# A change to a kernel

A Trainium2 kernel in Tile for eight cores. Each change is traced through the code before it is run; then its result is given, and at the end why.

## The inputs

From the reference program:

~~~python
kernel_name = 'mk_prb_d1_jaxref_r2_8f5806'
_drawn_inputs = setup_float32
def setup_float32(seed: int=0):
    np.random.seed(seed)
    _w = jnp.asarray
    def _L0_attn_setup():
        import jax, jax.numpy as jnp
        import numpy as np
        D_MODEL = 512
        N_HEADS = 64
        D_HEAD = D_MODEL // N_HEADS
        B = 2
        S = 1024
        def _xavier(key, fan):
            lim = np.sqrt(6.0 / (2 * fan)).astype(np.float32)
            return jax.random.uniform(key, (fan, fan), dtype=jnp.float32, minval=-lim, maxval=lim)
        key = jax.random.key(0)
        ks = jax.random.split(key, 9)
        blim = 1.0 / np.sqrt(D_MODEL)
        def bias(k):
            return jax.random.uniform(k, (D_MODEL,), dtype=jnp.float32, minval=-blim, maxval=blim)
        return {'x': jax.random.normal(ks[0], (B, S, D_MODEL), dtype=jnp.float32), 'Wq': _xavier(ks[1], D_MODEL), 'bq': bias(ks[2]), 'Wk': _xavier(ks[3], D_MODEL), 'bk': bias(ks[4]), 'Wv': _xavier(ks[5], D_MODEL), 'bv': bias(ks[6]), 'Wo': _xavier(ks[7], D_MODEL), 'bo': jnp.zeros((D_MODEL,), dtype=jnp.float32), 'beta': jnp.zeros((1,), dtype=jnp.float32)}
    _L0_attn_in = _L0_attn_setup()
    def _L0_ffn_setup():
        import jax, jax.numpy as jnp
        import numpy as np
        FP8_MAX = 448.0
        key = jax.random.key(0)
        k_x, k_w, k_b = jax.random.split(key, 3)
        B, S, IN, OUT = (4, 4096, 512, 512)
        x = jax.random.normal(k_x, (B, S, IN), dtype=jnp.float32)
        w_fp32 = jax.random.normal(k_w, (OUT, IN), dtype=jnp.float32)
        weight_fp8 = w_fp32.astype(jnp.float8_e4m3fn).astype(jnp.float32)
        bias = jax.random.normal(k_b, (OUT,), dtype=jnp.float32)
        input_scale = jnp.ones((1,), dtype=jnp.float32)
        weight_scale = jnp.ones((1,), dtype=jnp.float32)
        return {'x': x, 'weight_fp8': weight_fp8, 'bias': bias, 'input_scale': input_scale, 'weight_scale': weight_scale}
    _L0_ffn_in = _L0_ffn_setup()
    _d = {'L0_attn_x': _L0_attn_in['x'], 'L0_attn_Wq': _L0_attn_in['Wq'], 'L0_attn_bq': _L0_attn_in['bq'], 'L0_attn_Wk': _L0_attn_in['Wk'], 'L0_attn_bk': _L0_attn_in['bk'], 'L0_attn_Wv': _L0_attn_in['Wv'], 'L0_attn_bv': _L0_attn_in['bv'], 'L0_attn_Wo': _L0_attn_in['Wo'], 'L0_attn_bo': _L0_attn_in['bo'], 'L0_attn_beta': _L0_attn_in['beta'], 'L0_ffn_weight_fp8': _L0_ffn_in['weight_fp8'], 'L0_ffn_bias': _L0_ffn_in['bias'], 'L0_ffn_input_scale': _L0_ffn_in['input_scale'], 'L0_ffn_weight_scale': _L0_ffn_in['weight_scale']}
    _x0 = _d['L0_attn_x']
    _d['L0_attn_x'] = jax.random.normal(jax.random.fold_in(jax.random.key(0), 1), (4, 2048, 512), dtype=_x0.dtype)
    del _x0
    return _d
def setup_float32(seed=0):
    import zlib
    import numpy as np
    out = dict(_drawn_inputs(seed))
    spreads = {'L0_attn_bo': (0.0, 0.8)}
    factors = {'L0_attn_Wq': 8.0,
     'L0_attn_bq': 24.819,
     'L0_attn_Wk': 8.0,
     'L0_attn_bk': 27.858,
     'L0_attn_Wv': 8.0,
     'L0_attn_bv': 8.0,
     'L0_attn_Wo': 8.0}
    for name, (base, spread) in spreads.items():
        noise = np.random.default_rng([zlib.crc32(name.encode()), seed]).standard_normal(out[name].shape)
        drawn = base * np.exp(spread * noise) if base else spread * noise
        out[name] = jnp.asarray(drawn.astype(out[name].dtype))
    for name, factor in factors.items():
        out[name] = (out[name] * factor).astype(out[name].dtype)
    return out
def setup_inputs():
    return {k: jnp.asarray(v).astype(jnp.bfloat16) for k, v in setup_float32(0).items()}
~~~

## The kernel

This version passes the check below.

~~~python
import ml_dtypes
import numpy as np
import concourse.bass as bass
from concourse import mybir
from concourse.libnrt import (
    PhysicalAddress,
    get_dma_mask_from_physical,
    logical_to_physical_core_id,
)
BF = mybir.dt.bfloat16
F32 = mybir.dt.float32
OP = mybir.AluOpType
AF = mybir.ActivationFunctionType
ET = mybir.EngineType
AX = mybir.AxisListType
U16 = mybir.dt.uint16
def input_shard_spec():
    return {"L0_attn_x": (("core_a", "core_b"), "hbm", None)}
def _consts():
    p = np.arange(128)
    t = np.zeros((128, 820), np.float32)
    head = (p[:, None] // 8) % 4
    t[:, 0:4] = head == np.arange(4)[None]
    t[:, 4:148] = (p[:, None] // 8) == (np.arange(144) // 9)[None]
    t[:, 148:180] = np.arange(32)[None] >= (p[:, None] % 32)
    t[:, 180:308] = np.eye(128)
    t[:, 308:820] = -1.0 * ((p[:, None] % 64) == (np.arange(512) // 8)[None])
    return t.astype(ml_dtypes.bfloat16)
def _peer(arm, rank):
    core = arm.logical - arm.logical % 8 + rank
    phys = logical_to_physical_core_id(core, arm.node_id_4)
    pa = PhysicalAddress.from_phys(phys, node_id=arm.node_id_4)
    return pa, get_dma_mask_from_physical(arm.pa.phys, pa.phys)
def _mask_between(arm, src, dst):
    base = arm.logical - arm.logical % 8
    s = logical_to_physical_core_id(base + src, arm.node_id_4)
    d = logical_to_physical_core_id(base + dst, arm.node_id_4)
    return get_dma_mask_from_physical(s, d)
def kernel(tc, ins, outs):
    from contextlib import ExitStack
    nc = tc.nc
    x = ins["L0_attn_x"]
    W = {n: ins["L0_attn_W" + n] for n in "qkvo"}
    W["f"] = ins["L0_ffn_weight_fp8"]
    out = outs[0]
    NB = 8
    V, A, G, PE = nc.vector, nc.scalar, nc.gpsimd, nc.tensor
    def bc(ap, shape):
        return ap.broadcast_to(shape)
    es = ExitStack()
    with es:
        P1 = es.enter_context(tc.tile_pool(name="p1", bufs=1))
        Q2 = es.enter_context(tc.tile_pool(name="q2", bufs=2))
        PT = es.enter_context(tc.tile_pool(name="pt", bufs=1, space=bass.MemoryType.PSUM))
        PW = es.enter_context(tc.tile_pool(name="pw", bufs=1, space=bass.MemoryType.PSUM))
        PX = es.enter_context(tc.tile_pool(name="px", bufs=1, space=bass.MemoryType.PSUM))
        PS = es.enter_context(tc.tile_pool(name="ps", bufs=3, space=bass.MemoryType.PSUM))
        PO = es.enter_context(tc.tile_pool(name="po", bufs=1, space=bass.MemoryType.PSUM))
        K2 = es.enter_context(tc.tile_pool(name="k2", bufs=2))
        K3 = es.enter_context(tc.tile_pool(name="k3", bufs=3))
        ph1 = ExitStack()
        R1 = ph1.enter_context(tc.tile_pool(name="r1", bufs=1))
        R2 = ph1.enter_context(tc.tile_pool(name="r2", bufs=2))
        R3 = ph1.enter_context(tc.tile_pool(name="r3", bufs=3))
        es.enter_context(tc.manual_schedule())
        x_sb = P1.tile([128, NB, 512], BF, name="x_sb")
        xr = x.rearrange("o (b p) d -> p (o b) d", p=128)
        WT = {n: P1.tile([128, 4, 512], BF, name="wt_" + n) for n in "kqvfo"}
        def load_x(eng, b, n):
            eng.dma_start(x_sb[:, b : b + n, :], xr[:, b : b + n, :])
        def load_w(n):
            nc.sync.dma_start_transpose(WT[n][:], W[n][:, :])
        table = nc.inline_tensor(_consts(), name="ctab")
        cst = P1.tile([128, 820], BF, name="cst")
        def load_cst(eng, c0, c1):
            eng.dma_start(cst[:, c0:c1], table[:, c0:c1])
        load_x(nc.sync, 0, 1)
        load_w("k")
        load_x(A, 1, 1)
        load_cst(G, 180, 308)
        load_w("q")
        load_cst(nc.sync, 308, 820)
        load_cst(nc.sync, 0, 180)
        load_x(nc.sync, 4, 2)
        load_x(nc.sync, 6, 2)
        load_w("v")
        mask4 = P1.tile([128, 4], F32, name="mask4")
        smask = cst[:, 4:148]
        causal = cst[:, 148:180]
        ident = cst[:, 180:308]
        headneg = cst[:, 308:820]
        warm = P1.tile([128, 1], F32, name="warm")
        ones = P1.tile([1, 128], BF, name="ones")
        mhalf = P1.tile([128, 2], F32, name="mhalf")
        zero = P1.tile([128, 512], BF, name="zero")
        V.memset(warm[:], 0.0)
        V.memset(zero[:], 0.0)
        V.memset(ones[:], 1.0)
        V.memset(mhalf[:], -0.5)
        first = P1.tile([1, 128], BF, name="first")
        V.memset(first[:], 0.0)
        V.memset(first[:, 0:1], -1.0)
        A.activation(warm[:], warm[:], AF.Exp)
        load_x(A, 2, 2)
        idle = PW.tile([128, 512], F32, name="w")
        def spin(n, idle=idle):
            for _ in range(n):
                PE.matmul(idle[:], zero[:, 0:128], zero[:], start=True, stop=True)
        rows = R1.tile([1, 3, 512], BF, name="rows")
        for i, n in enumerate("kqv"):
            G.dma_start(rows[:, i, :], ins["L0_attn_b" + n][:].unsqueeze(0))
        scal = P1.tile([128, 4], BF, name="scal")
        for i, n in enumerate(("L0_attn_beta", "L0_ffn_input_scale", "L0_ffn_weight_scale")):
            G.dma_start(scal[:, i : i + 1], ins[n][:].unsqueeze(0).broadcast_to([128, 1]))
        be = P1.tile([128, 1], F32, name="be")
        sw = P1.tile([128, 1], F32, name="sw")
        rin = P1.tile([128, 1], F32, name="rin")
        rbc = R1.tile([128, 2, 512], BF, name="rbc")
        crow = P1.tile([128, 512], F32, name="crow")
        vbd = [P1.tile([128, 2, 4, 4, 144], BF, name=f"vbd{i}") for i in range(2)]
        carry = P1.tile([128, 4, 72], BF, name="carry")
        csend = P1.tile([128, 4, 72], BF, name="csend")
        out_sb = x_sb
        mv = P1.tile([128, NB, 2], F32, name="mv")
        st6 = P1.tile([128, NB, 6], F32, name="st6")
        pk = P1.tile([128, NB, 2], F32, name="pk")
        pky = P1.tile([128, NB, 2], F32, name="pky")
        vep = P1.tile([128, NB], F32, name="vep")
        MAG = float(1.5 * 2 ** 14)
        xnT, xqT, qT, kT, xns, xqs = {}, {}, {}, {}, {}, {}
        def stats(b):
            V.bn_stats(st6[:, b, :], x_sb[:, b, :])
            V.bn_aggr(mv[:, b, :], st6[:, b, :])
        def scales(b):
            bs = slice(b, b + 2)
            V.tensor_scalar(vep[:, bs], mv[:, bs, 1], 1e-5, None, OP.add)
            G.tensor_tensor(pk[:, bs, 0], vep[:, bs], mhalf[:], OP.pow)
        def offsets_g(b):
            bs = slice(b, b + 2)
            G.tensor_tensor(pk[:, bs, 1], mv[:, bs, 0], pk[:, bs, 0], OP.mult)
            G.tensor_scalar(pk[:, bs, 1], pk[:, bs, 1], -1.0, None, OP.mult)
        def center(b):
            A.activation(xns[b // 2][:, b % 2, :], x_sb[:, b, :], AF.Identity, bias=pk[:, b, 1:2], scale=pk[:, b, 0:1])
            G.memset(xns[b // 2][:, b % 2, 0:1], 1.0)
        def quick(b):
            xn = xns[b // 2][:, b % 2, :]
            V.tensor_scalar(xn, x_sb[:, b, :], mv[:, b, 0:1], pk[:, b, 0:1], OP.subtract, OP.mult)
            V.memset(xn[:, 0:1], 1.0)
        def new_xn(pr):
            xns[pr] = R2.tile([128, 2, 512], BF, name="xn")
            xnT[pr] = R3.tile([128, 2, 4, 128], BF, name="xnT")
        def flip_xn(pr):
            nc.sync.dma_start_transpose(xnT[pr][:].rearrange("p b k t -> p (b k) t"), xns[pr][:].rearrange("p b d -> p (b d)"))
        ys = {}
        def quant(b):
            if b % 2 == 0:
                ys[b // 2] = R2.tile([128, 2, 512], F32, name="y")
            A.activation(ys[b // 2][:, b % 2, :], x_sb[:, b, :], AF.Identity, bias=pky[:, b, 1:2], scale=pky[:, b, 0:1])
        def quant_steps():
            for pr in range(4):
                xqs[pr] = R2.tile([128, 2, 512], BF, name="xq")
                xq = xqs[pr][:].rearrange("p b d -> p (b d)")
                hi = ys[pr][:].rearrange("p b d -> p (b d)").bitcast(U16).rearrange("p (n two) -> p n two", two=2)[:, :, 1]
                V.tensor_scalar(xq.bitcast(U16), hi, 8.0, None, OP.add)
                yield
                V.tensor_scalar(xq.bitcast(U16), xq.bitcast(U16), 0xFFF0, None, OP.bitwise_and)
                yield
                V.tensor_scalar(xq, xq, MAG, MAG, OP.add, OP.subtract)
                yield
                V.tensor_scalar(xq, xq, 448.0, -448.0, OP.min, OP.max)
                flip_to(xqT, xqs, "xqT", pr, (0, 1))
                yield
        steps = quant_steps()
        def requant(n):
            for _ in range(n):
                next(steps)
        acc = PO.tile([128, 2, 512], F32, name="o")
        acx = PX.tile([128, 512], F32, name="x")
        wbs, fps = {}, {"k": acx[:], "q": acc[:, 1, :], "v": acc[:, 0, :]}
        def fold_row(n):
            PE.matmul(fps[n], ones[:], WT[n][0:1, 0, :], start=True, stop=True, skip_group_check=True)
            wbs[n] = R2.tile([128, 512], BF, name="wb")
            A.copy(wbs[n][:], fps[n])
        def fold_bias(i, n):
            PE.matmul(fps[n], first[:], rows[:, i, :], start=False, stop=True, skip_group_check=True)
        def fold_sub(n):
            for k in range(1, 4):
                V.tensor_tensor(WT[n][:, k, :], WT[n][:, k, :], wbs[n][:], OP.subtract)
            V.tensor_tensor(WT[n][:, 0, :], WT[n][:, 0, :], fps[n], OP.subtract)
        v_sb = P1.tile([128, NB, 4, 16, 9], BF, name="v_sb")
        sall = P1.tile([128, NB, 4, 2, 72], BF, name="sall")
        run = acc[:, 0, 0:288].rearrange("p (g e) -> p g e", e=72)
        loc = acc[:, 1, 0:288].rearrange("p (g e) -> p g e", e=72)
        late = []
        kx, qx, kps, qps, ms, mTs, zs = {}, {}, {}, {}, {}, {}, {}
        def proj(n, b):
            ps = PS.tile([128, 512], F32, name="s")
            for k in (1, 2, 3, 0):
                PE.matmul(ps[:], xnT[b // 2][:, b % 2, k, :], WT[n][:, k, :], start=(k == 1), stop=(k == 0), skip_group_check=True)
            return ps
        def peak_k(b):
            ms[b] = K3.tile([128, 128], BF, name="m")
            V.tensor_reduce(ms[b][:, 0:64], kps[b][:].rearrange("p (h d) -> p h d", d=8), AX.X, OP.max)
        def peak_q(b):
            V.tensor_reduce(ms[b][:, 64:128], qps[b][:].rearrange("p (h d) -> p h d", d=8), AX.X, OP.max)
        def turn(b):
            mps = PT.tile([128, 128], BF, name="t")
            PE.transpose(mps[:], ms[b][:], ident)
            mTs[b] = K3.tile([128, 128], BF, name="mT")
            A.copy(mTs[b][:], mps[:])
        kq, kqT = {}, {}
        def KX(b):
            return kq[b][:, 0, :] if b >= NB - 2 else kx[b // 2][:, b % 2, :]
        def QX(b):
            return kq[b][:, 1, :] if b >= NB - 2 else qx[b // 2][:, b % 2, :]
        def KT(b):
            return kqT[b][:, 0, :, :] if b >= NB - 2 else kT[b // 2][:, b % 2, :, :]
        def QT(b):
            return kqT[b][:, 1, :, :] if b >= NB - 2 else qT[b // 2][:, b % 2, :, :]
        def expo(b):
            pr, j = b // 2, b % 2
            if b >= NB - 2:
                kq[b] = P1.tile([128, 2, 512], BF, name=f"kq{b}")
            elif j == 0:
                kx[pr] = K3.tile([128, 2, 512], BF, name="kx")
                qx[pr] = K2.tile([128, 2, 512], BF, name="qx")
            PE.matmul(kps[b][:], mTs[b][0:64, :], headneg[0:64, :], start=False, stop=True, skip_group_check=True)
            PE.matmul(qps[b][:], mTs[b][64:128, :], headneg[64:128, :], start=False, stop=True, skip_group_check=True)
            A.activation(KX(b), kps[b][:], AF.Exp, scale=be[:])
        def expo_q(b):
            A.activation(QX(b), qps[b][:], AF.Exp, scale=be[:])
        def sums(b):
            k3 = KX(b).rearrange("p (h d) -> p h d", d=8)
            if b == NB - 1:
                zs[b] = K2.tile([128, 16, 4], F32, name="z1")
                V.tensor_reduce(zs[b][:].rearrange("p a h -> p (a h)"), k3, AX.X, OP.add)
                return
            z4 = K2.tile([128, 64, 4], F32, name="z4")
            z2 = K2.tile([128, 64, 2], F32, name="z2")
            zs[b] = K2.tile([128, 16, 4], F32, name="z1")
            G.tensor_tensor(z4[:], k3[:, :, 0:4], k3[:, :, 4:8], OP.add)
            G.tensor_tensor(z2[:], z4[:, :, 0:2], z4[:, :, 2:4], OP.add)
            G.tensor_tensor(zs[b][:].rearrange("p a h -> p (a h)"), z2[:, :, 0], z2[:, :, 1], OP.add)
        def invert(b):
            with nc.allow_low_precision(reason="one weight per key, in numerator and denominator alike"):
                V.reciprocal(v_sb[:, b, :, :, 8], zs[b][:].rearrange("p a h -> p h a"))
        vps = {}
        def project_v(b, ks):
            if ks[0] == 1:
                vps[b] = PW.tile([128, 64, 8], F32, name="w")
            for k in ks:
                PE.matmul(vps[b][:].rearrange("p (h a) d -> p h a d", h=4), xnT[b // 2][:, b % 2, k, :], WT["v"][:, k, :].rearrange("p (a h d) -> p h a d", h=4, d=8), start=(k == 1), stop=(k == 0))
        def values(b):
            vv = v_sb[:, b, :, :, :].rearrange("p h a e -> p (h a) e")
            V.tensor_tensor(vv[:, :, 0:8], vps[b][:], bc(vv[:, :, 8:9], [128, 64, 8]), OP.mult)
        def states(b, js):
            for j in js:
                n = 64 * j + 64
                for g in range(4):
                    for u in range(2):
                        a = 4 * g + 2 * u
                        rr = slice(64 * u, 64 * u + 64)
                        dst = (run if j else late[0] if b == NB - 1 else loc)[rr, g, :]
                        st = g == 0 and (b == 0 or j == 0)
                        PE.matmul(dst.rearrange("p (i h e) -> p i h e", i=2, h=4), KX(b)[0:n, 32 * a : 32 * a + 64], v_sb[0:n, b, :, a : a + 2, :].rearrange("p h i e -> p i h e"), start=st, stop=True, skip_group_check=True)
        def keep_run(b):
            A.copy(sall[:, b + 1, :, 1, :] if b < NB - 1 else csend[:], run)
        def keep(b):
            A.copy(sall[:, b, :, 0, :], late[0] if b == NB - 1 else loc)
        def flip_to(d, s, nm, pr, js):
            if 0 in js:
                d[pr] = P1.tile([128, 2, 4, 128], BF, name=f"{nm}{pr}")
            sl = slice(js[0], js[-1] + 1)
            nc.sync.dma_start_transpose(d[pr][:, sl, :, :].rearrange("p b k t -> p (b k) t"), s[pr][:, sl, :].rearrange("p b d -> p (b d)"))
        def flip(b):
            pr, j = b // 2, b % 2
            if b >= NB - 2:
                kqT[b] = P1.tile([128, 2, 4, 128], BF, name=f"kqT{b}")
                nc.sync.dma_start_transpose(kqT[b][:].rearrange("p b k t -> p (b k) t"), kq[b][:].rearrange("p b d -> p (b d)"))
                return
            if j == 0:
                return
            js = (0, 1)
            flip_to(kT, kx, "kT", pr, js)
            flip_to(qT, qx, "qT", pr, js)
        PD = es.enter_context(tc.tile_pool(name="pd", bufs=1, space=bass.MemoryType.DRAM))
        vd = [PD.tile([256, 576], BF, name=f"vd{i}") for i in range(4)]
        def drain(pr):
            nc.sync.dma_start(vd[pr][:].rearrange("(b p) f -> p b f", p=128), v_sb[:, 2 * pr : 2 * pr + 2, :, :, :].rearrange("p b h a e -> p b (h a e)"))
        def fill(pr):
            t = vbd[pr % 2]
            for h in range(4):
                nc.sync.dma_start(
                    t[32 * h : 32 * h + 32, :, :, h, :].rearrange("p b j f -> p (b j) f"),
                    vd[pr][:].rearrange("(q s) (h f) -> h s q f", s=32, f=144)[h],
                )
        pts, kbds = {}, {}
        def widen(b, hs, eng=V):
            pr, pj = b // 2, b % 2
            if b not in kbds:
                kbds[b] = Q2.tile([128, 16, 4, 32], BF, name="kbd")
            for h in hs:
                src = KT(b).rearrange("p g (j s) -> p (g j) s", s=32)
                if eng is A:
                    A.activation(kbds[b][:, :, h, :], src, AF.Copy, scale=mask4[:, h : h + 1])
                else:
                    eng.tensor_scalar(kbds[b][:, :, h, :], src, mask4[:, h : h + 1], None, OP.mult)
        tops = {}
        def extend(eng, b):
            eng.tensor_tensor(sall[:, b, :, 1, :], sall[:, b, :, 1, :], carry[:], OP.add)
            eng.tensor_tensor(sall[:, b, :, 0, :], sall[:, b, :, 0, :], sall[:, b, :, 1, :], OP.add)
        def tidy(b):
            tops[b] = Q2.tile([128, 8, 2, 72], BF, name="top")
            f = sall[:, b, :, :, :].rearrange("p g j e -> p (g j) e")
            V.tensor_tensor(tops[b][:], bc(f.unsqueeze(2), [128, 8, 2, 72]), bc(smask.rearrange("p (u e) -> p u e", u=2).unsqueeze(1), [128, 8, 2, 72]), OP.mult)
        def scores(b, half, spare=False):
            pr, pj = b // 2, b % 2
            if half == 0:
                pts[b] = [Q2.tile([128, 4, 192], BF, name=f"pt{i}") for i in range(4)]
            sc = [PS.tile([128, 2, 192], F32, name="s") if i < 3 else PX.tile([128, 2, 192], F32, name="x") for i in range(4) if not (spare and i == 2)]
            if spare:
                sc.insert(2, PT.tile([128, 2, 192], F32, name="t"))
            for g in range(2 * half, 2 * half + 2):
                for j in range(4):
                    c0 = 96 * (j // 2) + 64 * (j % 2)
                    nq = 64 - 32 * (j % 2)
                    for i in range(4):
                        rr = slice(32 * i, 32 * i + 32)
                        PE.matmul(sc[i][:, g % 2, c0 : c0 + nq], kbds[b][rr, 4 * g + j, :, :].rearrange("p h s -> p (h s)"), QT(b)[rr, g, 32 * j : 32 * j + nq], start=True, stop=True)
            return sc
        def pour(b, sc, i, half, eng=A):
            dst = pts[b][i][:, 2 * half : 2 * half + 2, :]
            if eng is A:
                A.copy(dst, sc[i][:])
            else:
                eng.tensor_copy(dst, sc[i][:])
        def gate(b, i, g0, g1, eng):
            d = pts[b][i][:, g0:g1, :].rearrange("p g (r c s) -> p (g r) c s", r=2, c=3)[:, :, 0:3:2, :]
            m = bc(causal.unsqueeze(1).unsqueeze(1), [128, 2 * (g1 - g0), 2, 32])
            eng.tensor_tensor(d, d, m, OP.mult)
        def local(b, ob, first):
            pr, pj = b // 2, b % 2
            for w in range(2):
                for i in range(4):
                    for g in range(4):
                        a = 4 * g + i
                        for r in range(2):
                            j = 2 * r + w
                            c0, nq = 96 * r + 64 * w, 64 - 32 * w
                            PE.matmul(ob[32 * j : 32 * j + nq, g // 2, 144 * (g % 2) + 36 * i : 144 * (g % 2) + 36 * i + 36].rearrange("p (h e) -> p h e", e=9), pts[b][i][:, g, c0 : c0 + nq], vbd[pr % 2][:, pj, j, :, 9 * a : 9 * a + 9], start=(first and g % 2 == 0 and i == 0 and w == 0), stop=True, skip_group_check=True)
        def past(b, ob, first):
            pr, pj = b // 2, b % 2
            top = tops[b][:].rearrange("p (g j) u e -> p g j (u e)", g=4)
            for g in range(4):
                for h in range(2):
                    cs = slice(64 * h, 64 * h + 64)
                    PE.matmul(ob[cs, g // 2, 144 * (g % 2) : 144 * (g % 2) + 144], QT(b)[:, g, cs], top[:, g, 1 - h, :], start=(first and g % 2 == 0), stop=True, skip_group_check=True, tile_position=(0, 64 * h))
        def normalize(b, ob):
            o_sb = Q2.tile([128, 4, 128], BF, name="o_sb")
            rd = Q2.tile([128, 2, 32], F32, name="rd")
            of = ob[:, :, 0:288].rearrange("p u (q e) -> p u q e", e=9)
            V.reciprocal(rd[:], of[:, :, :, 8])
            for u in range(2):
                V.tensor_tensor(
                    o_sb[:, 2 * u : 2 * u + 2, :].rearrange("p g (q d) -> p (g q) d", d=8),
                    of[:, u, :, 0:8],
                    bc(rd[:, u, :].unsqueeze(2), [128, 32, 8]), OP.mult)
            return o_sb
        def ffn(b):
            if b < NB - 2:
                fo = [(PW.tile([128, 512], F32, name="w"), 0, 512)]
            else:
                fo = [(PW.tile([128, 256], F32, name="w"), 0, 256), (PS.tile([128, 256], F32, name="s"), 256, 512)]
            for f, c0, c1 in fo:
                ffn_part(b, f, c0, c1)
            return fo
        def ffn_part(b, f, c0, c1):
            for k in range(4):
                PE.matmul(f[:], xqT[b // 2][:, b % 2, k, :], WT["f"][:, k, c0:c1], start=(k == 0), stop=False, skip_group_check=True)
            if b >= NB - 2:
                PE.matmul(f[:], ident, xc[:, b, c0:c1], start=False, stop=False, skip_group_check=True)
        def turn_o(b, o_sb):
            tps = PT.tile([128, 4, 128], BF, name="t")
            for g in range(4):
                PE.transpose(tps[:, g, :], o_sb[:, g, :], ident)
            oT = Q2.tile([128, 4, 128], BF, name="oT")
            for u in range(2):
                A.copy(oT[:, 2 * u : 2 * u + 2, :], tps[:, 2 * u : 2 * u + 2, :])
            return oT
        def finish(b, fo, oT):
            for f, c0, c1 in fo:
                for k in range(4):
                    PE.matmul(f[:], oT[:, k, :], WT["o"][:, k, c0:c1], start=False, stop=(k == 3), skip_group_check=True)
            for f, c0, c1 in fo:
                if b < NB - 2:
                    V.tensor_tensor(out_sb[:, b, c0:c1], f[:], xc[:, b, c0:c1], OP.add)
                elif b == NB - 1 and c0:
                    V.tensor_copy(out_sb[:, b, c0:c1], f[:])
                else:
                    A.copy(out_sb[:, b, c0:c1], f[:])
        spin(10)
        stats(0)
        stats(1)
        scales(0)
        G.memset(vbd[0][:].bitcast(F32), 0.0)
        new_xn(0)
        fold_row("k")
        for b in range(2):
            quick(b)
            tp = PS.tile([128, 4, 128], BF, name="s")
            for k in range(4):
                PE.transpose(tp[:, k, :], xns[0][:, b, 128 * k : 128 * k + 128], ident)
            A.copy(xnT[0][:, b, :, :], tp[:])
        fold_bias(0, "k")
        spin(2)
        fold_sub("k")
        stats(2)
        G.memset(vbd[1][:].bitcast(F32), 0.0)
        A.activation(be[:], scal[:, 0:1], AF.Exp)
        slots = {3: (0, 2, 1), 4: (1, 2, 1), 5: (1, 2, 1), 6: (1, 2, 1), 7: (1, 0, 0)}
        for t in range(NB):
            if t != 1:
                kps[t] = proj("k", t)
                peak_k(t)
            requant(slots.get(t, (0, 0, 0))[0])
            if t == 0:
                fold_row("q")
                spin(2)
                fold_bias(1, "q")
                spin(2)
                fold_sub("q")
                stats(3)
                scales(2)
            qps[t] = proj("q", t)
            peak_q(t)
            if t == 0:
                kps[1] = proj("k", 1)
                new_xn(1)
                for b in (2, 3):
                    quick(b)
                flip_xn(1)
                peak_k(1)
            if t in (1, 2):
                c = 2 * t + 2
                stats(c)
                stats(c + 1)
                scales(c)
                offsets_g(c)
                G.tensor_scalar(pky[:, c : c + 2, :], pk[:, c : c + 2, :], rin[:], None, OP.mult)
            if t:
                invert(t - 1)
            requant(slots.get(t, (0, 0, 0))[1])
            if t == 0:
                fold_row("v")
            if t >= 2:
                states(t - 2, (1, 0))
            if t == 7:
                keep_run(5)
            first_ks = {0: (), 1: (1, 2, 3, 0)}.get(t, (1,))
            if t:
                project_v(t - 1, first_ks)
            turn(t)
            if 1 <= t < 3:
                quant(t - 1)
            if 3 <= t < 7:
                A.activation(WT["f"][:, t - 3, :], WT["f"][:, t - 3, :], AF.Copy, scale=sw[:])
            if t > 1:
                project_v(t - 1, (2, 3, 0))
            elif t:
                spin(1, PS.tile([128, 512], F32, name="s"))
            else:
                spin(2)
                fold_bias(2, "v")
            expo(t)
            if t == 0:
                spin(3)
            expo_q(t)
            if 2 <= t < 7:
                keep_run(t - 2)
            if t >= 2:
                keep(t - 2)
            if t == 7:
                widen(0, range(4))
            if t:
                values(t - 1)
            sums(t)
            requant(slots.get(t, (0, 0, 0))[2])
            if t == 0:
                fold_sub("v")
                V.reciprocal(rin[:], scal[:, 1:2])
                offsets_g(0)
                G.tensor_scalar(pky[:, 0:2, :], pk[:, 0:2, :], rin[:], None, OP.mult)
                offsets_g(2)
                G.tensor_scalar(pky[:, 2:4, :], pk[:, 2:4, :], rin[:], None, OP.mult)
                G.tensor_tensor(sw[:], scal[:, 1:2], scal[:, 2:3], OP.mult)
                G.tensor_copy(mask4[:], cst[:, 0:4])
                G.memset(carry[:], 0.0)
                G.memset(sall[:, 0, :, 1, :], 0.0)
            if t in (1, 2):
                c = 2 * t + 2
            if 1 <= t < 3:
                new_xn(t + 1)
                center(2 * t + 2)
                center(2 * t + 3)
                flip_xn(t + 1)
            if t == 0:
                load_w("f")
                load_w("o")
            if t == 2:
                for i, n in enumerate(("L0_attn_bo", "L0_ffn_bias")):
                    G.dma_start(rbc[:, i, :], ins[n][:].unsqueeze(0).broadcast_to([128, 512]))
            if t == 3:
                G.tensor_tensor(crow[:], rbc[:, 0, :], rbc[:, 1, :], OP.add)
            for b in {3: (2, 3), 4: (4, 5), 5: (6, 7)}.get(t, ()):
                quant(b)
            for b in {4: (0, 1), 5: (2, 3), 6: (4, 5), 7: (6, 7)}.get(t, ()):
                G.tensor_tensor(x_sb[:, b, :], x_sb[:, b, :], crow[:], OP.add)
            flip(t)
            if t in (2, 4, 6):
                drain(t // 2 - 1)
            if t == 4:
                fill(0)
            if t == 5:
                fill(1)
        sc = scores(0, 0, True)
        invert(7)
        project_v(7, (1, 2, 3, 0))
        for i in range(4):
            pour(0, sc, i, 0, A if i else V)
        for i in range(2):
            gate(0, i, 0, 2, G)
        states(6, (1, 0))
        keep_run(6)
        sc = scores(0, 1)
        values(7)
        drain(3)
        keep(6)
        late.append(PT.tile([128, 4, 72], F32, name="t")[:])
        states(7, (1, 0))
        for i in range(2, 4):
            gate(0, i, 0, 2, V)
        for i in range(2):
            pour(0, sc, i, 1, V)
        pour(0, sc, 2, 1)
        keep_run(7)
        pour(0, sc, 3, 1)
        for i in range(4):
            gate(0, i, 2, 4, V)
        fo = ffn(0)
        widen(1, (0, 1))
        widen(1, (2, 3), A)
        keep(7)
        xc = x_sb
        ph1.close()
        PR = es.enter_context(tc.tile_pool(name="pr", bufs=1, reuse_waits="tile"))
        recv = PR.tile([128, NB - 2, 7, 512], BF, name="recv")
        tail = [PR.tile([128, 7, 256], BF, name=f"tail{i}") for i in range(4)]
        outf = out.rearrange("n (h b p) d -> p (n h) b d", p=128, b=NB)
        def ship(b, cols, groups, sem):
            nc.sync.dma_start(outf[:, 0, b, :], out_sb[:, b, :])
            for arm in tc.SwitchCoreId([ET.Pool, ET.SP], n=128):
                r = arm.logical % 8
                for i, (c0, c1) in enumerate(cols):
                    land = recv[:, b] if b < NB - 2 else tail[2 * (b - NB + 2) + i][:]
                    at = [sem + i * len(groups) + k for k in range(len(groups))]
                    if r:
                        pa, m = _peer(arm, 0)
                        k = [r in range(*g) for g in groups].index(True)
                        own = {"local_sem": cc.sems[13]} if b == NB - 1 else {}
                        cc.remote_dma(land[:, r - 1, :], out_sb[:, b, c0:c1], remote_sem=cc.sems[at[k]], pid=pa.pnc, routing_id=pa.rid, dma_engine_mask=m, **own)
                        if own and i == len(cols) - 1:
                            cc.wait_inc(cc.sems[13], len(cols) * bin(m).count("1"), block_collective=True)
                        continue
                    for k, (g0, g1) in enumerate(groups):
                        n = sum(bin(_mask_between(arm, s, 0)).count("1") for s in range(g0, g1))
                        cc.wait_inc(cc.sems[at[k]], n, acquire=[land[:, g0 - 1 : g1 - 1, :]])
                        nc.sync.dma_start(outf[:, g0:g1, b, c0:c1], land[:, g0 - 1 : g1 - 1, :])
        cc = es.enter_context(tc.collective(replica_groups=[list(range(8))], shared_outs=[carry[:], recv[:]] + [t[:] for t in tail], sems=14))
        for arm in tc.SwitchCoreId([ET.Pool], n=128):
            r = arm.logical % 8
            if r % 2 == 0:
                pa, m = _peer(arm, r + 1)
                cc.remote_dma(carry[:], csend[:], remote_sem=cc.sems[0], pid=pa.pnc, routing_id=pa.rid, dma_engine_mask=m)
            else:
                cc.wait_inc(cc.sems[0], bin(_mask_between(arm, r - 1, r)).count("1"), acquire=[carry[:]])
        extend(G, 1)
        ob = PO.tile([128, 2, 512], F32, name="o")
        local(0, ob, True)
        sc = scores(1, 0)
        widen(2, range(4))
        for i in range(4):
            pour(1, sc, i, 0, V if i == 1 else A)
        for i in range(2):
            gate(1, i, 0, 2, G)
        spin(4, PT.tile([128, 512], F32, name="t"))
        extend(V, 0)
        tidy(0)
        sc = scores(1, 1)
        for i in range(4):
            pour(1, sc, i, 1)
        past(0, ob, False)
        sc = scores(2, 0)
        spin(2, PT.tile([128, 512], F32, name="t"))
        for i in range(2):
            gate(1, i, 2, 4, G)
        for i in range(2):
            pour(2, sc, i, 0)
        extend(G, 2)
        for i in range(2):
            gate(2, i, 0, 2, G)
        tidy(1)
        o_sb = normalize(0, ob)
        for b in range(1, NB - 1):
            oT = turn_o(b - 1, o_sb)
            gate(b, 2, 0, 4, V)
            gate(b, 3, 0, 4, V)
            tidy(b + 1)
            if b + 2 < NB:
                widen(b + 2, (0, 1))
                extend(G, b + 2)
            ob = PO.tile([128, 2, 512], F32, name="o")
            past(b, ob, True)
            if b > 1:
                sc = scores(b + 1, 0)
                for i in range(4):
                    pour(b + 1, sc, i, 0)
                for i in range(2):
                    gate(b + 1, i, 0, 2, G)
            else:
                for i in range(2, 4):
                    pour(2, sc, i, 0)
            finish(b - 1, fo, oT)
            local(b, ob, False)
            if b in (1, 3):
                fill(2 + b // 2)
            ship(b - 1, ((0, 512),), ((1, 8),), b)
            sc = scores(b + 1, 1)
            for i in range(4):
                pour(b + 1, sc, i, 1)
            for i in range(2):
                gate(b + 1, i, 2, 4, G)
            o_sb = normalize(b, ob)
            if b + 2 < NB:
                widen(b + 2, (2, 3))
            fo = ffn(b)
        b = NB - 1
        halves = ((0, 256), (256, 512))
        oT = turn_o(b - 1, o_sb)
        gate(b, 2, 0, 4, V)
        gate(b, 3, 0, 4, V)
        ob = PO.tile([128, 2, 512], F32, name="o")
        past(b, ob, True)
        finish(b - 1, fo[:1], oT)
        local(b, ob, False)
        o_sb = normalize(b, ob)
        finish(b - 1, fo[1:], oT)
        ship(b - 1, halves, ((1, 8),), b)
        fo = [(PW.tile([128, 256], F32, name="w"), 0, 256), (PS.tile([128, 256], F32, name="s"), 256, 512)]
        ffn_part(b, *fo[0])
        oT = Q2.tile([128, 4, 128], BF, name="oT")
        tps = [PT.tile([128, 2, 128], BF, name="t"), PX.tile([128, 2, 128], BF, name="x")]
        for u in range(2):
            for g in range(2):
                PE.transpose(tps[u][:, g, :], o_sb[:, 2 * u + g, :], ident)
        A.copy(oT[:, 0:2, :], tps[0][:])
        V.tensor_copy(oT[:, 2:4, :], tps[1][:])
        ffn_part(b, *fo[1])
        finish(b, fo, oT)
        ship(b, halves, ((1, 4), (4, 8)), b + 2)
~~~

## The check

Each version is built for the chip and then run in the instruction-level simulator with its race detector on. The run must end, and the outputs must be finite and agree with the reference within bounds. A version can fail by a data race, a semaphore race, a deadlock, NaN or inf, wrong values, a read of memory that it has not written, or a refusal by the build. The simulator fills memory that was never written with NaN and refuses most reads of bytes that still belong to an earlier tile. Tile gives a tile its slot at its first write; tiles of one tag take their slots in the order in which the code first writes them, while other ready work may be reordered; a deadlock over slots is found when the kernel is built. The race detector takes semaphore waits and drains, with what follows from them, as order. Queue order serves between TensorE's matmuls and transposes, except in the row-tile case below; on another engine it does not order a compute instruction's write after an earlier compute instruction's read, whatever the distance. It also counts as data races, when nothing orders them, two engines on one PSUM bank and 32-partition quadrant, reads included; two matmuls from different row tiles of one tiling mode into one bank and quadrant; and two Pool instructions in which different Q7 cores both read or both write the same 16 partitions, the cores being counted from each operand's start partition. A wait on an engine's compute instruction covers its earlier compute instructions. Most reads of SBUF or PSUM bytes last written under another tensor's name are refused, padding included.

## Change 1, to the kernel above

~~~diff
--- before.py
+++ after.py
@@ -598,13 +598,13 @@
         sc = scores(1, 1)
         for i in range(4):
             pour(1, sc, i, 1)
+        spin(1, PT.tile([128, 512], F32, name="t"))
         past(0, ob, False)
+        spin(3, PT.tile([128, 512], F32, name="t"))
         sc = scores(2, 0)
-        spin(2, PT.tile([128, 512], F32, name="t"))
         for i in range(2):
             gate(1, i, 2, 4, G)
-        for i in range(2):
-            pour(2, sc, i, 0)
+        pour(2, sc, 0, 0)
         extend(G, 2)
         for i in range(2):
             gate(2, i, 0, 2, G)
@@ -627,7 +627,7 @@
                 for i in range(2):
                     gate(b + 1, i, 0, 2, G)
             else:
-                for i in range(2, 4):
+                for i in range(1, 4):
                     pour(2, sc, i, 0)
             finish(b - 1, fo, oT)
             local(b, ob, False)
~~~

### Trace

1. The diff in order.
 - Hunk 1a adds `spin(1, PT.tile(...))` after the pours of `scores(1, 1)`: PSUM tag "t" of PT, bufs=1.
 - Hunk 1b replaces `spin(2, ...)` after `scores(2, 0)` by `spin(3, ...)` before it: same tag.
 - Hunk 1c replaces the loop `pour(2, sc, i, 0)` for i = 0, 1 by `pour(2, sc, 0, 0)` alone: SBUF tag "pt1", PSUM tag "s".
 - Hunk 2, in the b == 1 branch, changes `range(2, 4)` to `range(1, 4)`, so the pour for i = 1 happens there.

2. Spins. Each call makes a [128, 512] F32 tile, 2048 bytes, one bank, and writes it by `PE.matmul(idle[:], zero[:, 0:128], zero[:], start=True, stop=True)`. `zero` was set by `V.memset(zero[:], 0.0)`. Could the single "t" slot cycle? Users in order: `late[0]`, spin(4), spin(1), spin(3), then `turn_o(0)`. The last reader of `late[0]` is `keep(7)`, issued before all the spins. Nothing reads a spin tile, so each is free after its own matmuls, and all of these writers are TensorE instructions of full-array shape. The Trainium skill's TensorE page states that matmuls start and complete in program order, so successive writes of the bank are ordered. No cycle, no conflict.

3. The "s" and "x" slots. `scores(2, 0)` takes three "s" tiles and one "x". Previously two pours freed two "s" tiles early; now one does. Who writes "s" next? In the loop at b = 1: `turn_o(0)` uses "t", `past` uses "o", and `finish(0, ...)` uses the existing "w". The next new "s" is in `scores(2, 1)`, after hunk 2's pours 1, 2, 3. All four tiles are therefore read before their slots are needed. The second PX write, also in `scores(2, 1)`, follows pour 3. No deadlock over slots from this.

4. Index coverage of the pours for block 2, half 0: i = 0 early, then i = 1, 2, 3. Each runs once, and all four quarters are filled in the end. `sc` still names the `scores(2, 0)` list at that point, since b == 1 skips the `b > 1` branch.

5. The consumers between the two pour places. After the early pour the code still has `extend(G, 2)` and then `for i in range(2): gate(2, i, 0, 2, G)`. The gate does `d = pts[b][i][:, g0:g1, :]...[:, :, 0:3:2, :]` and `eng.tensor_tensor(d, d, m, OP.mult)`. For i = 0, d was written by `pour(2, sc, 0, 0)`. For i = 1, d is `pts[2][1][:, 0:2, :]`, columns 0..31 and 64..95 of each 96-column group. Who has written it?

6. Writers of `pts[2][1]`: it is created in `scores(2, 0)` by `Q2.tile([128, 4, 192], BF, name="pt1")`, which writes nothing. The only pours into it are `pour(2, sc, 1, 0)`, now inside the loop, and `pour(2, sc, 1, 1)`, later still. So the gate for i = 1 is the first access, both read and write. Tile derives dependencies from accesses in traced order, so the later pour becomes a successor of the gate and cannot move ahead of it.

7. What bytes does that read meet? Q2 has bufs=2, so tag "pt1" runs `pts[0][1]`, `pts[1][1]`, `pts[2][1]`; the third takes the slot of `pts[0][1]`, released after `local(0, ob, True)`. Those bytes were last written under `pts[0][1]` by its pours and gates. The in-place multiply reads them before anything is written under the new tile. That is a read of another tile's data, which the simulator refuses, whatever the timing of the engines.

8. Would anything be wrong even without that refusal? The later `pour(2, sc, 1, 0)` overwrites groups 0..1 with ungated scores. The loop's remaining Pool gates are `gate(b + 1, i, 2, 4, G)`, and the V gates cover i = 2, 3. So `local(2, ...)` would use acausal entries for i = 1, groups 0 and 1, giving wrong values in block 2.

9. Weighing. The spin moves and slot orders close. The fault is the gate on `pts[2][1]` placed ahead of its pour: the stale read is certain on every schedule and comes before the wrong values of step 8 can reach an output. The operands are legal for Pool (bf16 SBUF), so a build refusal has no visible ground. The forecast is a failure by a read of bytes that still hold an earlier tile's data.

Verdict before the run: it reads memory that it has not written, or goes out of bounds (chance of passing: 2 in 100).

### Result

The version read memory that it had not written, or went out of bounds.

~~~text
concourse.bass_interp.WorkerFailure: Worker process crashed during simulation: 1 (exit code 1), 2 (exit code 1), 3 (exit code 1), 4 (exit code 1), 5 (exit code 1), 6 (exit code 1), 7 (exit code 1), 8 (exit code 1)
Worker 1 raised RuntimeError: Attempt to read data for sbuf tensor pt1_1264 (id: 132) accessed memory that's potentially conflicting with
- pt1_793 (line 319, id: 116)
(The other workers' errors are in this exception's `raised`, and on stderr.)
~~~

## Trying a fix

Step 7 found this fault: `pt1_1264` (id 132) is `pts[2][1]`, and `pt1_793` (line 319, id 116) is the slot's earlier tile, `pts[0][1]`. The gate for i = 1 must follow its pour, so it moves with that pour into the b == 1 branch.

~~~diff
--- before.py
+++ after.py
@@ -607,6 +607,5 @@
         pour(2, sc, 0, 0)
         extend(G, 2)
-        for i in range(2):
-            gate(2, i, 0, 2, G)
+        gate(2, 0, 0, 2, G)
         tidy(1)
         o_sb = normalize(0, ob)
@@ -630,4 +629,5 @@
                 for i in range(1, 4):
                     pour(2, sc, i, 0)
+                gate(2, 1, 0, 2, G)
             finish(b - 1, fo, oT)
             local(b, ob, False)
~~~

The first access to `pts[2][1]` becomes its pour, and the gate then masks groups 0 and 1 once, before `local(2, ...)` reads them. The other gates already follow their pours. No tile or PSUM slot is added, and all three late pours still precede `scores(2, 1)`. The spins only reuse the "t" bank in TensorE order. A small risk remains of a second fault in the moved spins that the first one hid. Chance of passing: 94 in 100.

The patched version passed the check.

The run confirms that each half-0 gate of block 2 now follows its pour and that the moved spins bring no second fault; the patched version was not run on a chip. The patch cures the fault and keeps every moved spin and pour. It gives up only the early place of the i = 1 gate, which its later pour rules out. The two hunks were tested together, neither alone.

## Why change 1 failed

The deciding rule is the check's: most reads of bytes that still belong to an earlier tile are refused, this in-place gate's read among them. `gate` works in place, so it needs its tile written first. Before the change, both early pours stood ahead of both early gates.

A chip would be harmed too (not run): the later pour would overwrite the gated bytes with unmasked scores, and `local(2, ...)` would use acausal entries.

The trace in hindsight. Steps 5 to 7 decided it, and they hold. The message confirms the tag, and that the older owner is another tile of that tag.

Step 5's "columns 0..31 and 64..95 of each 96-column group" is right, recounted from r=2, c=3, s=32. In step 2, "full-array shape" fits the spins and `turn_o(0)` but not `late[0]`, which `states(7, (1, 0))` writes with 64-row, 64-column matmuls. The step's conclusion stands, since the next tile of the slot waits for `keep(7)`.

Step 8's second fault, unmasked scores in block 2, was not reached by the failing run. The patched version does not have it, since its gate follows the pour. The failing version was built and reached the simulation, so its result already bears out that the slots of steps 2 and 3 do not deadlock; it does not settle the rest of step 2's spin findings, but the patched version keeps those lines and passed.

To carry over. When a change moves a write of a tile to a later place, look between the old and new places for every read of the bytes that it writes, in-place operations included. Each such read must still come after the write that it needs, so move the read back behind it or leave the write where it was.
